# A change to a kernel

A Trainium2 kernel in raw Bass. Each change is traced through the code before it is run; then its result is given, and at the end why.

## The inputs

From the reference program:

~~~python
kernel_name = 'mk_decoder_postln_d2_seqx_r8_49f7e9'
~~~

The reference program's inputs, by name, type and shape:

~~~text
x: float32 [8, 56, 256]
ctx_2048: float32 [8, 1500, 256]
mask_BxS2_ik0: int32 [8, 1500]
L0_attn_Wq: float32 [256, 2048]
L0_attn_bq: float32 [2048]
L0_attn_Wk: float32 [256, 2048]
L0_attn_bk: float32 [2048]
L0_attn_Wv: float32 [256, 2048]
L0_attn_bv: float32 [2048]
L0_attn_Wo: float32 [2048, 256]
L0_attn_bo: float32 [256]
L0_xattn_Wq: float32 [256, 256]
L0_xattn_bq: float32 [256]
L0_xattn_Wkv: float32 [256, 512]
L0_xattn_bkv: float32 [512]
L0_xattn_Wp: float32 [256, 256]
L0_xattn_bp: float32 [256]
L0_ffn_w1: float32 [256, 256]
L0_ffn_w3: float32 [256, 256]
L0_ffn_w2: float32 [256, 256]
L0_ffn_wr: float32 [8, 256]
L1_attn_Wq: float32 [256, 256]
L1_attn_bq: float32 [256]
L1_attn_Wk: float32 [256, 256]
L1_attn_bk: float32 [256]
L1_attn_Wv: float32 [256, 256]
L1_attn_bv: float32 [256]
L1_attn_Wo: float32 [256, 256]
L1_attn_bo: float32 [256]
L1_xattn_Wq: float32 [256, 256]
L1_xattn_bq: float32 [256]
L1_xattn_Wk: float32 [256, 256]
L1_xattn_bk: float32 [256]
L1_xattn_Wv: float32 [256, 256]
L1_xattn_bv: float32 [256]
L1_xattn_Wo: float32 [256, 256]
L1_xattn_bo: float32 [256]
L1_xattn_ln_gamma: float32 [256]
L1_xattn_ln_beta: float32 [256]
L1_xattn_residual_scale: float32 []
L1_ffn_gate_weight: float32 [8, 256]
L1_ffn_gate_up_weights: float32 [8, 352, 256]
L1_ffn_down_weights: float32 [8, 256, 176]
L1_ffn_shared_gate_up: float32 [704, 256]
L1_ffn_shared_down: float32 [256, 352]
~~~

## The kernel

This version passes the check below. Parts that the changes do not touch are left out, as marked.

~~~python
from contextlib import ExitStack
import numpy as np
import concourse.bass as bass
from concourse import mybir
from concourse.alu_op_type import AluOpType as ALU
F32 = mybir.dt.float32
BF16 = mybir.dt.bfloat16
F16 = mybir.dt.float16
I16 = mybir.dt.int16
I32 = mybir.dt.int32
U32 = mybir.dt.uint32
ACT = mybir.ActivationFunctionType
AX = mybir.AxisListType
B, T, D, S = 8, 56, 256, 1500
TOKENS = B * T
TP = 2 * T
TT = TOKENS // TP
C2 = D // 128
KEYS = B * S
KP = 125
KT = KEYS // KP
H = 16
HD = D // H
DH0 = 128
EPS = 1e-5
LN255 = float(np.log(255.0))
MASKED = -1e30
E, F, FS = 8, 176, 352
UNIT = 2 * KP
V_STEP = 2
UNITS = KEYS // UNIT
PAIRS = H // 2
BLOCK = 500
BLOCKS = KEYS // BLOCK
TILES_PER_BLOCK = BLOCK // KP
LAG = 2
PRODUCT_LAG = 2
CUTS = 7
CHUNKS = 4
CHUNK = KEYS // CHUNKS
CHUNK_LOADS = 6
SPLIT_SCALE = 16.0
UNSCALE = 1.0 / (SPLIT_SCALE * SPLIT_SCALE)
ROUND_AT = 1024.0
# ... lines 45 to 50 stand in the diff
        self.held = []
    def sem(self, name):
        self.held.append(self.nc.alloc_semaphore(name))
        return self.held[-1]
    def renew_sems(self):
        with self.nc.Block() as block:
            @block.gpsimd
            def _(pool):
                for sem in self.held:
                    pool.sem_clear(sem)
        for sem in self.held:
            self.nc.release_semaphore(sem)
        self.held = []
    def sems(self, prefix, names):
        return {n: self.sem(f"{prefix}_{n}") for n in names.split()}
def linker(engine, sem, before=0):
    done = [before]
    def link(instruction):
        done[0] += 1
        instruction.then_inc(sem, 1)
        engine.wait_ge(sem, done[0])
    return link
def bcast(ap, shape):
    return ap.broadcast_to(shape)
NORM_SEMS = "var_ready std_ready x_ready xT_psum xT_ready"
def norm_vector(nc, dve, link, k, s, y):
    link(nc.vector.tensor_tensor(k.sum[:], y, k.res[:], ALU.add))
    for t in range(TT):
        last = nc.vector.bn_stats(k.stats[:, t, :], k.sum[:, t, :])
    link(last)
    for t in range(TT):
        last = nc.vector.bn_aggr(k.mv[:, t, :], k.stats[:, t, :])
    last.then_inc(s["var_ready"], 1)
    dve.wait_ge(s["std_ready"], 1)
    link(nc.vector.reciprocal(k.rstd[:], k.std[:]))
    for t in range(TT):
        last = nc.vector.tensor_scalar(k.x_tok[:, t, :], k.sum[:, t, :], k.mv[:, t, 0:1],
                                       k.rstd[:, t:t + 1], ALU.subtract, ALU.mult)
    last.then_inc(s["x_ready"], 1)
def norm_scalar(nc, act, k, s, xT_psum):
    act.wait_ge(s["var_ready"], 1)
    nc.scalar.activation(k.std[:], k.mv[:, :, 1], ACT.Sqrt, bias=EPS).then_inc(s["std_ready"], 1)
# ... lines 93 to 134 left out
def attention_vector(nc, dve, k, s, add_term, sc):
# ... lines 136 to 140 left out
    for g in range(GROUPS + 1):
# ... lines 142 to 150 left out
        if g >= 1:
# ... lines 152 to 156 left out
            nc.vector.tensor_tensor(k.prob[:, i % 2], k.expo[:, i % 2],
                                    bcast(k.row[:, i % 2, 8:12].unsqueeze(2), [TP, 4, TP]),
                                    ALU.mult).then_inc(s["p_ready"], 1)
def attention_scalar(nc, act, k, s, pt, o, place_output):
    for g in range(GROUPS + 3):
        if g < GROUPS:
# ... lines 163 to 165 left out
            for j in range(4):
                last = nc.scalar.activation(k.expo[:, g % 2, j], k.shift[:, g % 2, j], ACT.Exp,
                                            bias=k.row[:, g % 2, j:j + 1],
# ... lines 169 to 181 left out
def attention_buffers(nc, ctx, k):
    buffer = lambda name: ctx.enter_context(nc.sbuf_tensor(f"{name}_{k.phase}", [TP, 2, 4, TP], F32))
    k.shift, k.expo, k.prob, k.probT = buffer("shift"), buffer("expo"), buffer("prob"), buffer("probT")
    k.row = ctx.enter_context(nc.sbuf_tensor(f"row_{k.phase}", [TP, 2, 12], F32))
def layer0_attention(nc, k, d):
    k.phase = "a0"
    with ExitStack() as ctx:
# ... lines 189 to 203 left out
        ps = ctx.enter_context(nc.psum_tensor("a0_ps", [128, 8, 512], F32))
        s = k.sems("a0", "kv_w kv_bias kv_split kv_rows x wqk0 wqk1 wqk2 wqk3 wv wo bias qk_ready q_evac k_evac v_ready v_evac idm mask res y q_pair "
# ... lines 206 to 208 left out
        with nc.Block() as block:
            @block.sync
            def _(sp):
                sp.dma_start(k.x_T[:], d["x_T"].rearrange("(c p) n -> p c n", p=128)).then_inc(s["x"], 16)
                for i in range(4):
                    of = slice(i * 4 * DH0, (i + 1) * 4 * DH0)
                    for n, name in enumerate(("a0_Wq", "a0_Wk")):
                        sp.dma_start(w[:, n, :, of], d[name].rearrange("(c p) n -> p c n", p=128)[:, :, of])\
# ... lines 217 to 304 left out
            def _(act):
                act.dma_start(bqk[:], d["a0_bqk"]).then_inc(s["bias"], 16)
                act.dma_start(bv[:], d["a0_bv"].partition_broadcast(TP)).then_inc(s["bias"], 16)
                act.dma_start(bo[:], d["a0_bo"].partition_broadcast(TP)).then_inc(s["bias"], 16)
                act.dma_start(k.x_tok[:], d["x"].rearrange("(t p) n -> p t n", p=TP)).then_inc(s["bias"], 16)
                act.wait_ge(s["bias"], 64)
                for h in range(H):
                    act.wait_ge(s["qk_ready"], 2 * h + 1)
                    nc.scalar.activation(q_T[:, :, h], ps[:, 2 * (h % 2), 0:TOKENS], ACT.Identity,
                                         bias=bqk[:, 0, h:h + 1]).then_inc(s["q_evac"], 1)
                def place_output(g, bank):
                    h = 4 * (g % 4)
                    return nc.scalar.activation(
                        o_T[:, h:h + 4, (g // 4) * TP:(g // 4 + 1) * TP],
                        bank[:, 0:4 * TP].rearrange("p (j t) -> p j t", j=4), ACT.Copy)
                attention_scalar(nc, act, k, s, pt, o, place_output)
                norm_scalar(nc, act, k, s, ps[:, 0:2, 0:TOKENS])
            @block.vector
            def _(dve):
                link = linker(dve, s["res"])
                dve.wait_ge(s["bias"], 64)
                link(nc.vector.tensor_tensor(k.res[:], k.x_tok[:],
                                             bcast(bo[:].unsqueeze(1), [TP, TT, D]), ALU.add))
                for h in range(H):
                    dve.wait_ge(s["qk_ready"], 2 * h + 2)
                    nc.vector.tensor_scalar(k_T[:, h, :], ps[:, 2 * (h % 2) + 1, 0:TOKENS],
                                            bqk[:, 1, h:h + 1], None, ALU.add).then_inc(s["k_evac"], 1)
                for i in range(TT * 4):
                    t, n = i // 4, i % 4
                    dve.wait_ge(s["v_ready"], i + 1)
                    nc.vector.tensor_tensor(v[:, t, n * 512:(n + 1) * 512], ps[0:TP, 4 + i % 2, :],
                                            bv[:, n * 512:(n + 1) * 512], ALU.add).then_inc(s["v_evac"], 1)
                dve.wait_ge(s["mask"], 1)
                def add_term(g, out, scores):
                    return nc.vector.scalar_tensor_tensor(
                        out, scores[0:TP, 0:4 * TP].rearrange("p (j t) -> p j t", j=4), float(1.0 / np.sqrt(DH0)),
                        bcast(mask[:].unsqueeze(1), [TP, 4, TP]), ALU.mult, ALU.add)
                attention_vector(nc, dve, k, s, add_term, sc)
                dve.wait_ge(s["y"], 1)
                norm_vector(nc, dve, link, k, s, y)
def load_keys(sp, k, pair, chunk):
    at = slice(chunk * CHUNK, (chunk + 1) * CHUNK)
    for side in range(2):
        h = 2 * pair + side
        for j, part in enumerate(K_PARTS):
            if part is not None:
                row = 64 * side + 16 * j
                sp.dma_start(k.kx[row:row + 16, pair % 2, at], k.k_parts[part, h * HD:(h + 1) * HD, at])\
                    .then_inc(k.kx_loaded[pair % 2][chunk], 16)
TIMES = (PAIRS + 1) * BLOCKS + LAG
# ... lines 355 to 361 stand in the diff
def side_halves(T):
    mid, late = BLOCKS + LAG + 1, T - PAIRS * BLOCKS
    if SIDE_FROM <= T < SIDE_FROM + SIDE_EARLY:
        return [4 * (T - SIDE_FROM) + i for i in range(4)]
    if mid <= T < PAIRS * BLOCKS:
        return [4 * SIDE_EARLY + i for i in range(SIDE_MID)
                if T == mid + i * (PAIRS * BLOCKS - mid) // SIDE_MID]
    if 0 <= late < 4 * SIDE_LATE:
        return [4 * (UNITS - SIDE_LATE) + late]
    return []
def folded_pair(T):
    pair, at = divmod(second(T) - BLOCKS - 2, BLOCKS)
    return pair if at == 0 and 0 <= pair < PAIRS - 1 else None
def steps(T):
    scoring, again = T < PAIRS * BLOCKS, 0 <= second(T) < PAIRS * BLOCKS
    sides = side_halves(T)
    for what, i in ORDER:
        if what in ("pair", "one", "mixed") and scoring or what in ("score", "product") and again:
            yield what, i
        if (what, i) == ("pair", 0) and T % BLOCKS == 1 and 0 < T // BLOCKS <= PAIRS:
            yield "maxima", T // BLOCKS - 1
        if (what, i) in SIDE_PLACES and sides:
            yield "side", sides.pop(0)
    if folded_pair(T) is not None:
        yield "fold", folded_pair(T)
def ring_places():
    at, n = {}, 0
    for T in range(TIMES):
        for what, i in steps(T):
            if what in ("pair", "one", "mixed"):
                at[what, T, i] = n
                n += 2 if what == "pair" else 1
            elif what in ("maxima", "side", "fold"):
                at[what, i] = n
                n += 1
    at["fold", PAIRS - 1] = n
    return at
def layer0_cross_attention(nc, k, d):
    with ExitStack() as ctx:
        sb = lambda n, sh, dt=F32: ctx.enter_context(nc.sbuf_tensor(n, sh, dt))
        SLOTS = 6
# ... lines 403 to 405 left out
        kx = k.kx
# ... lines 407 to 437 left out
        ones_row = sb("c0_onesrow", [16, BLOCK], F16)
        top = sb("c0_top", [128, 2, 7, BLOCKS])
        row = sb("c0_row", [128, 3, 7])
        row_parts = sb("c0_rowparts", [128, 2, 7, 3], F16)
        offset = sb("c0_offset", [KP, TOKENS], F16)
        total = sb("c0_total", [KP, 32])
        fold = sb("c0_fold", [128, 2 * (HD + 1)])
        late = lambda np_, at, n: values[0:np_, KT * D // 2 + at:KT * D // 2 + at + n]
        expo = late(KP, 0, 5376).rearrange("p (s a n) -> p s a n", s=SLOTS, a=2)
        probs = late(KP, 5376, 2688).bitcast(F16).rearrange("p (s a n) -> p s a n", s=SLOTS, a=2)
        groups_out = late(128, 8064, 896).rearrange("p (s n) -> p s n", s=2)
        out = late(TP, 8960, 1088).rearrange("p (g t a e) -> p g t a e", g=PAIRS, t=TT, a=2)
        scaled = late(TP, 10048, 1024).rearrange("p (g t a e) -> p g t a e", g=PAIRS, t=TT, a=2)
        inv = late(TP, 11072, PAIRS * TT * 2)
        ctx_rows = late(TP, 11136, 1024).rearrange("p (t n) -> p t n", t=TT)
        ctx_T = late(128, 0, 896).rearrange("p (c n) -> p c n", c=C2)
        v_sums = parts[0:KP].rearrange("p s i c n -> p (s i c n)")[:, 0:6 * 2 * D]\
            .rearrange("p (g a n) -> p g a n", g=6, a=2)
        w = k.sum_all[:, 0:2 * D].rearrange("p (c n) -> p c n", c=C2)
        bias = k.sum_all[0:TP, 2 * D:3 * D]
        side_w = k.shared_w[:].rearrange("p (i c n) -> p i c n", i=2, c=C2)
        side_bk = sb("c0_sidebk", [128, C2])
        side_bv = k.shared_rows
        side_k = k_back_all[:, 0:4 * UNIT].rearrange("p (s c n) -> p s c n", s=2, c=C2)
        side_v = halves_all[0:KP, 0:4 * H * (HD + 1)].rearrange("p (s t h e) -> p s t h e", s=2, t=2, e=HD + 1)
        ps = ctx.enter_context(nc.psum_tensor("c0_ps", [128, 8, 512], F32))
        cs = k.sems("b0", "ones ones_row l0 l1 l2 kv k_max v_unit v_seen v_read k_scale k_inv k_int k_float k_back hi lo kT "
                   "placed stored vlink vzero v_reduced v_scale v_inv v_times v_int v_steps "
                   "q_load q q_link q_halves q_turned q_out q_stored")
        s = k.sems("c0", "side_w side_l0 side_l1 side_st0 side_st1 side_ones qx qx_zero q_mixed kx_ones w const "
                   "given taken rows link scored2 exp rounded vlink pv pv_sb tail ctx ctxT ctxT_sb y "
                   + NORM_SEMS)
        loaded = [cs["l0"], cs["l1"], cs["l2"]]
        ctx_src = d["ctx_T"].rearrange("(c p) n -> p c n", p=128)
        kd = k.k_parts
        turned = ps[:, 6:8, :].bitcast(F16).rearrange("p b (i c j n) -> p b i c j n", i=2, c=C2, j=2)
        q_ps = ps[0:TP, 6:8, :].rearrange("p b (t n) -> p (b t) n", n=D)
        q_turned = ps[:, 6:8, :].bitcast(F16)[:, :, 0:C2 * TOKENS].rearrange("p i (c n) -> p i c n", c=C2)
        side_loaded, side_stored = (s["side_l0"], s["side_l1"]), (s["side_st0"], s["side_st1"])
# ... lines 477 to 483 stand in the diff
                for u in range(IN_LOOP):
                    step(r, u)
                    if (r, u) in after:
                        after[r, u]()
            with engine.Fori(2, ROUNDS) as r:
                for u in range(IN_LOOP):
                    step(r, u)
            flush(ROUNDS)
        def behind(work, r, u, lag):
            if u >= lag:
                work(r, u - lag)
            elif not (isinstance(r, int) and r == 0):
                work(r - 1, u - lag + IN_LOOP)
        def wait_unit(engine, sem, r, u, lag=0, per_unit=1):
            if isinstance(r, int) and r * IN_LOOP + u < lag:
                return
            engine.wait_ge(sem, per_unit * (r * IN_LOOP + (u - lag + 1)))
        with nc.Block() as block:
            @block.sync
            def _(sp):
                def load_unit(m):
                    if m >= 2:
                        sp.wait_ge(s["taken"], place["side", 4 * (m - 2) + 3] + 1)
                    sp.dma_start(rows[:, m % 2], ctx_src[:, :, m * UNIT:(m + 1) * UNIT])\
                        .then_inc(side_loaded[m % 2], 16)
                def max_rows_of_ones(slot):
                    for side in range(2):
                        row = 64 * side + MAX_ROW
                        sp.dma_start(kx[row:row + 16, slot, :].rearrange("p (b n) -> p b n", n=BLOCK),
                                     bcast(ones_row[:].unsqueeze(1), [16, BLOCKS, BLOCK])).then_inc(s["kx_ones"], 16)
                def load(r, u):
                    wait_unit(sp, cs["kv"], r, u, 3)
                    sp.dma_start(rows[:, u % 3], ctx_src[:, :, bass.ds(r * (IN_LOOP * UNIT) + u * UNIT, UNIT)])\
                        .then_inc(loaded[u % 3], 16)
                def store(r, u):
                    if u % 2 == 0:
                        return
                    wait_unit(sp, cs["placed"], r, u)
                    if not (isinstance(r, int) and r == 0 and u == 1):
# ... lines 523 to 567 left out
                def load_projection():
                    sp.wait_ge(cs["v_times"], KT // V_STEP)
                    sp.dma_start(w, d["c0_Wp"].rearrange("(c p) n -> p c n", p=128)).then_inc(s["w"], 16)
                    sp.dma_start(bias, d["c0_bp"].partition_broadcast(TP)).then_inc(s["w"], 16)
                for T in range(TIMES):
                    for part in side_halves(T):
# ... lines 574 to 576 left out
                        sp.wait_ge(s["taken"], place["side", part] + 1)
# ... lines 578 to 596 left out
            def _(pool):
                nc.gpsimd.memset(ones_row[:], 1.0 / UNSCALE).then_inc(cs["ones_row"], 1)
# ... lines 599 to 604 left out
                        bcast(k_scale[:, u % 3, :].rearrange("p (j h) -> p j h", j=2).unsqueeze(3),
                              [KP, 2, H, HD]), ALU.mult).then_inc(cs["k_back"], 1)
                def low(r, u):
                    wait_unit(pool, cs["hi"], r, u)
                    nc.gpsimd.tensor_tensor(halves[:, u % 3, 1], k_back[:, u % 3], halves[:, u % 3, 0],
                                            ALU.subtract).then_inc(cs["lo"], 1)
                def step(r, u):
                    behind(scale_back, r, u, 1)
                    behind(low, r, u, 1)
                def flush(r):
                    behind(scale_back, r, 0, 1)
                    behind(low, r, 0, 1)
                rounds(pool, step, flush)
                for i in range(4):
                    pool.wait_ge(s["const"], i + 1)
                    of = slice((i % 2) * wide, (i % 2 + 1) * wide)
                    nc.gpsimd.affine_select(out=fold[:, of], in_=fold[:, of], compare_op=ALU.not_equal, fill=1.0,
                                            base=-32 * i, pattern=[[-1, wide]], channel_multiplier=1)\
                        .then_inc(s["const"], 1)
                pool.wait_ge(s["const"], 5)
                pool.wait_ge(cs["v_seen"], UNITS)
                nc.gpsimd.partition_all_reduce(v_reduced, v_max, KP, bass.bass_isa.ReduceOp.absmax)\
                    .then_inc(cs["v_reduced"], 1)
                pool.wait_ge(cs["v_inv"], 1)
                link = linker(pool, s["vlink"])
                def sum_values(group):
                    pool.wait_ge(cs["v_steps"], 8 * group + 8)
                    if group == 0:
                        pool.wait_ge(cs["stored"], (UNITS // 2) * 32)
                    tiles = v_steps[:, 16 * group:16 * group + 16, :].rearrange("p (j a) n -> p j a n", a=2)
                    link(nc.gpsimd.tensor_tensor(v_sums[:, group], tiles[:, 0], tiles[:, 1], ALU.add))
                    for j in range(2, 8):
                        link(nc.gpsimd.tensor_tensor(v_sums[:, group], v_sums[:, group], tiles[:, j], ALU.add))
                for i in range(KT // V_STEP):
                    at = v_rows[:, i * V_STEP:(i + 1) * V_STEP, :]
                    nc.gpsimd.tensor_tensor(at, at, bcast(v_inv.unsqueeze(1), [KP, V_STEP, D]), ALU.mult)\
                        .then_inc(cs["v_times"], 1)
                    pool.wait_ge(cs["v_times"], i + 1)
                    if i % 8 == 3 and i > 8:
# ... lines 644 to 650 stand in the diff
            def _(pe):
                pe.wait_ge(cs["ones"], 1)
                def project(r, u):
                    pe.wait_ge(loaded[u % 3], r * 32 + (u // 3 + 1) * 16)
                    wait_unit(pe, cs["k_int"], r, u, 3)
                    wait_unit(pe, cs["v_read"], r, u, 3)
                    for kv in range(2):
                        of = slice(kv * D, (kv + 1) * D)
                        bank = ps[0:KP, 2 * (u % 3) + kv, :]
                        nc.tensor.matmul(bank.rearrange("p (j n) -> p j n", j=2), ones[:],
                                         bcast(bias_rows[:, of].unsqueeze(1), [KP, 2, D]),
                                         start=True, stop=False, skip_group_check=True)
                        for j in range(2):
                            for c in range(C2):
                                last = nc.tensor.matmul(bank[:, j * D:(j + 1) * D],
                                                        rows[:, u % 3, c, j * KP:(j + 1) * KP],
                                                        kv_w[:, c, of], start=False, stop=(c == C2 - 1),
                                                        skip_group_check=True)
                    last.then_inc(cs["kv"], 1)
                def turn(r, u):
                    wait_unit(pe, cs["lo"], r, u)
                    wait_unit(pe, cs["placed"], r, u, 2)
                    for i in range(2):
                        for c in range(C2):
                            for j in range(2):
                                last = nc.tensor.transpose(turned[:, u % 2, i, c, j, 0:KP],
                                                           halves[:, u % 3, i, j, c * 128:(c + 1) * 128],
                                                           k.ident_h[0:KP, 0:KP])
                    last.then_inc(cs["kT"], 1)
                def step(r, u):
                    project(r, u)
                    behind(turn, r, u, 3)
                def query():
                    pe.wait_ge(cs["q_load"], 32)
                    for t in range(TT):
                        for c in range(C2):
                            last = nc.tensor.matmul(q_ps[:, t, :], k.x_T[:, c, t * TP:(t + 1) * TP], q_w[:, c, :],
                                                    start=(c == 0), stop=(c == C2 - 1))
                    last.then_inc(cs["q"], 1)
                def turn_queries():
                    for i in range(2):
                        pe.wait_ge(cs["q_halves"], i + 1)
                        for c in range(C2):
                            for t in range(TT):
                                last = nc.tensor.transpose(q_turned[:, i, c, t * TP:(t + 1) * TP],
                                                           q_halves[:, i, t, c * 128:(c + 1) * 128],
                                                           k.ident_h[0:TP, 0:TP])
                        last.then_inc(cs["q_turned"], 1)
# ... lines 699 to 706 stand in the diff
                        pe.wait_ge(k.kx_loaded[pair % 2][at // (BLOCKS // CHUNKS)],
                                   (pair // 2 + 1) * 16 * CHUNK_LOADS)
                def first(T, t, a, n):
                    pair, at = divmod(T, BLOCKS)
                    of, q0 = slice(64 * a, 64 * a + 64), 64 * a + t * 128
                    nc.tensor.matmul(ring(n)[:, 0:BLOCK], qx[of, pair, q0:q0 + 128],
                                     kx[of, pair % 2, at * BLOCK:(at + 1) * BLOCK],
                                     start=True, stop=True).then_inc(s["given"], 1)
                def both_heads(T, t):
                    n = place["pair", T, t]
                    ring_free(n + 1)
                    first(T, t, 0, n)
                    first(T, t, 1, n + 1)
                def one_head(T, a):
                    n = place["one", T, a]
                    ring_free(n)
                    first(T, 1, a, n)
                def mixed(T):
                    pair, at = divmod(T, BLOCKS)
                    n = place["mixed", T, 0]
                    ring_free(n)
                    nc.tensor.matmul(ring(n)[:, 0:BLOCK], q_mixed[:, pair, :],
                                     kx[:, pair % 2, at * BLOCK:(at + 1) * BLOCK],
                                     start=True, stop=True).then_inc(s["given"], 1)
                def maxima(pair):
                    n = place["maxima", pair]
                    pe.wait_ge(s["rows"], pair + 1)
                    ring_free(n)
                    for t in range(3):
                        nc.tensor.matmul(ring(n)[MAX_ROW:MAX_ROW + 3, t * 128:(t + 1) * 128],
                                         row_parts[:, pair % 2, t, :], k.ident_h[:], start=True, stop=True)
                        nc.tensor.matmul(ring(n)[64 + MAX_ROW:64 + MAX_ROW + 3, 64 + t * 128:64 + (t + 1) * 128],
                                         row_parts[:, pair % 2, 4 + t, :], k.ident_h[:], start=True, stop=True)
                    nc.tensor.matmul(ring(n)[MAX_ROW:MAX_ROW + 3, 384:448], row_parts[:, pair % 2, 3, :],
                                     k.ident_h[:, 0:64], start=True, stop=True)
                    nc.tensor.matmul(ring(n)[64 + MAX_ROW:64 + MAX_ROW + 3, 0:64], row_parts[:, pair % 2, 3, :],
                                     k.ident_h[:, 64:128], start=True, stop=True).then_inc(s["given"], 1)
                def side(part):
                    n = place["side", part]
                    m, kind, half = part // 4, part // 2 % 2, part % 2
                    a = m % 2
                    if part == 0:
                        pe.wait_ge(s["side_w"], 64)
                    if part % 4 == 0:
                        pe.wait_ge(side_loaded[a], (m // 2 + 1) * 16)
                    ring_free(n)
                    for c in range(C2):
                        if kind == 0:
                            last = nc.tensor.matmul(ring(n)[:, 0:UNIT],
                                                    side_w[:, 0, c, half * 128:(half + 1) * 128],
                                                    rows[:, a, c, :], start=(c == 0), stop=(c == C2 - 1))
                        else:
                            last = nc.tensor.matmul(ring(n)[0:KP, 0:D],
                                                    rows[:, a, c, half * KP:(half + 1) * KP],
                                                    side_w[:, 1, c, :], start=(c == 0), stop=(c == C2 - 1))
                    last.then_inc(s["given"], 1)
                def score(n):
# ... lines 764 to 775 stand in the diff
                    pair, at = divmod(b, KT // 2)
                    pe.wait_ge(s["rounded"], 2 * b + 2)
                    if at == 0 and pair > 0:
                        pe.wait_ge(s["pv_sb"], pair)
                    for g in range(4):
                        n = 2 * b + g // 2
                        nc.tensor.matmul(ps[32 * g:32 * g + 32, 3, 0:TOKENS], total[:],
                                         expo[:, n % SLOTS, g % 2, :], start=(at == 0), stop=False,
                                         skip_group_check=True)
                    for g in range(4):
                        n, h = 2 * b + g // 2, 2 * pair + g % 2
                        last = nc.tensor.matmul(ps[32 * g:32 * g + HD, 3, 0:TOKENS],
                                                v_steps[:, n % KT, h * HD:(h + 1) * HD],
                                                probs[:, n % SLOTS, g % 2, :], start=False, stop=True,
                                                skip_group_check=True)
                    if at % 8 == 7:
                        if b == 7:
                            pe.wait_ge(s["vlink"], 7 * (KT // 16))
                        for g in range(4):
                            h = 2 * pair + g % 2
                            last = nc.tensor.matmul(ps[32 * g:32 * g + HD, 3, 0:TOKENS],
                                                    v_sums[:, at // 8, g // 2, h * HD:(h + 1) * HD], offset[:],
                                                    start=False, stop=True, skip_group_check=True)
                    last.then_inc(s["pv"], 1)
                def fold_groups(pair):
                    n = place["fold", pair]
                    pe.wait_ge(s["pv_sb"], pair + 1)
                    ring_free(n)
                    for t in range(TT):
                        last = nc.tensor.matmul(ring(n)[0:TP, t * 2 * wide:(t + 1) * 2 * wide],
                                                groups_out[:, pair % 2, t * TP:(t + 1) * TP], fold[:],
                                                start=True, stop=True)
                    last.then_inc(s["given"], 1)
                pe.wait_ge(s["qx"], 16 * 6)
                pe.wait_ge(s["qx_zero"], 4)
                pe.wait_ge(s["kx_ones"], 32)
                pe.wait_ge(cs["k_int"], UNITS)
                pe.wait_ge(cs["v_read"], UNITS)
                pe.wait_ge(s["q_mixed"], 2)
                for T in range(TIMES):
# ... lines 816 to 822 left out
                    for what, i in steps(T):
                        if what == "pair":
                            both_heads(T, i)
                        elif what == "one":
# ... lines 827 to 833 left out
                        elif what == "score":
                            score(n + i)
                        elif what == "product" and n // 2 + i >= PRODUCT_LAG:
                            product(n // 2 + i - PRODUCT_LAG)
# ... lines 838 to 841 left out
                for b in range(PAIRS * KT // 2 - PRODUCT_LAG, PAIRS * KT // 2):
                    product(b)
# ... lines 844 to 855 left out
            def _(dve):
# ... lines 857 to 923 left out
                def highest(n, pair, tile, at):
                    dve.wait_ge(s["given"], n + 1)
                    nc.vector.tensor_reduce(top[:, pair % 2, tile, at:at + 1], ring(n)[:, 0:BLOCK], AX.X, ALU.max)\
                        .then_inc(s["taken"], 1)
                def last_maximum(pair):
                    T = (pair + 1) * BLOCKS - 1
                    return max(place["mixed", T, 0], place["one", T, 1])
                def cut_maxima(pair, step):
# ... lines 932 to 935 left out
                    elif step == 1:
                        last = nc.vector.tensor_scalar(row[:, 0, :], row[:, 1, :], -UNSCALE, None, ALU.mult)
# ... lines 938 to 944 left out
                def place_maxima(pair):
                    n = place["maxima", pair]
                    dve.wait_ge(s["given"], n + 1)
                    for a in range(2):
                        at = slice(64 * a + MAX_ROW, 64 * a + MAX_ROW + 3)
                        last = nc.vector.tensor_copy(qx[at, pair, :], ring(n)[at, 0:TOKENS])
                    last.then_inc(s["taken"], 1)
# ... lines 952 to 963 left out
                def take_side(part):
# ... lines 965 to 972 left out
                    if kind == 0:
                        last = nc.vector.tensor_scalar(side_k[:, a, half, :], ring(n)[:, 0:UNIT],
                                                       side_bk[:, half:half + 1], None, ALU.add)
                    else:
                        last = nc.vector.tensor_tensor(
                            side_v[:, a, half, :, 0:HD], ring(n)[0:KP, 0:D].rearrange("p (h e) -> p h e", e=HD),
                            side_bv[:].rearrange("p (h e) -> p h e", e=HD), ALU.add)
                    last.then_inc(s["taken"], 1)
                def take_fold(pair):
                    n = place["fold", pair]
                    dve.wait_ge(s["given"], n + 1)
                    nc.vector.tensor_copy(out[:, pair].rearrange("p t a e -> p (t a e)"),
                                          ring(n)[0:TP, 0:TT * 2 * wide]).then_inc(s["taken"], 1)
                for T in range(TIMES):
# ... lines 987 to 990 left out
                    for what, i in steps(T):
# ... lines 992 to 994 left out
                        elif what == "one":
                            highest(place["one", T, i], pair, 1 + 4 * i, at)
# ... lines 997 to 1004 left out
                        if at == 0 and T > 0 and what in ("pair", "one", "mixed"):
                            if cut == 0:
                                dve.wait_ge(s["taken"], last_maximum(pair - 1) + 1)
# ... lines 1008 to 1010 left out
                    if T == PAIRS * BLOCKS:
                        dve.wait_ge(s["taken"], last_maximum(PAIRS - 1) + 1)
# ... lines 1013 to 1015 left out
                dve.wait_ge(s["taken"], place["fold", PAIRS - 1] + 1)
                link = linker(dve, s["tail"])
                dve.wait_ge(s["w"], 32)
                link(nc.vector.tensor_tensor(k.res[:], k.x_tok[:], bcast(bias.unsqueeze(1), [TP, TT, D]),
# ... lines 1020 to 1032 left out
            def _(act):
# ... lines 1034 to 1050 left out
                    if u % 2 == 0 and not (isinstance(r, int) and r == 0):
                        act.wait_ge(cs["stored"], (3 * r + (u // 2) - 2) * 32)
                    nc.scalar.activation(
                        parts[:, slot, :, :, at].rearrange("p i c (j n) -> p (i c) j n", j=2),
                        turned[:, u % 2, :, :, :, 0:KP].rearrange("p i c j n -> p (i c) j n"),
                        ACT.Copy).then_inc(cs["placed"], 1)
                def step(r, u):
                    keep_v(r, u)
                    behind(to_float, r, u, 1)
                    behind(place_keys, r, u, 3)
                    behind(high, r, u, 1)
                def flush(r):
                    for u in range(3):
                        if u == 0:
                            behind(to_float, r, u, 1)
                        behind(place_keys, r, u, 3)
                        if u == 0:
                            behind(high, r, u, 1)
                def take_queries():
                    for i in range(2):
                        act.wait_ge(cs["q_turned"], i + 1)
                        nc.scalar.activation(q_halves_T[:, i], q_turned[:, i], ACT.Copy).then_inc(cs["q_out"], 1)
                rounds(act, step, flush, {(0, 2): take_queries})
                for i in range(KT // V_STEP):
                    act.wait_ge(cs["v_times"], i + 1)
                    if i >= 2:
                        act.wait_ge(cs["v_steps"], i - 1)
                    nc.scalar.activation(v_int[:, i % 2], v_rows[:, i * V_STEP:(i + 1) * V_STEP, :], ACT.Copy)\
                        .then_inc(cs["v_int"], 1)
                    act.wait_ge(cs["v_int"], i + 1)
                    nc.scalar.activation(v_steps[:, i * V_STEP:(i + 1) * V_STEP, :], v_int[:, i % 2], ACT.Copy)\
                        .then_inc(cs["v_steps"], 1)
                act.wait_ge(cs["v_steps"], KT // V_STEP)
                def take_groups(pair):
                    act.wait_ge(s["pv"], (pair + 1) * (KT // 2))
                    if pair >= 2:
                        act.wait_ge(s["taken"], place["fold", pair - 2] + 1)
                    nc.scalar.activation(groups_out[:, pair % 2, :], pv, ACT.Copy).then_inc(s["pv_sb"], 1)
                for n in range(PAIRS * KT):
# ... lines 1090 to 1097 stand in the diff
                act.wait_ge(s["ctxT"], 1)
                nc.scalar.activation(ctx_T, ps[:, 0:2, 0:TOKENS], ACT.Copy).then_inc(s["ctxT_sb"], 1)
                norm_scalar(nc, act, k, s, ps[:, 4:6, 0:TOKENS])
def route_shift(nc, link, k, logits, shifted):
    r = k.route
    link(nc.vector.tensor_reduce(r[:, :, 24], logits, AX.X, ALU.max, negate=True))
    nc.vector.tensor_tensor(r[:, :, 0:8], logits, bcast(r[:, :, 24:25], [TP, TT, E]), ALU.add)\
        .then_inc(shifted, 1)
def route_choose(nc, link, k, gates, normalise, chosen):
    r = k.route
    link(nc.vector.tensor_reduce(r[:, :, 25], r[:, :, 8:16], AX.X, ALU.add))
    link(nc.vector.reciprocal(r[:, :, 26], r[:, :, 25]))
    link(nc.vector.tensor_tensor(r[:, :, 0:8], r[:, :, 8:16], bcast(r[:, :, 26:27], [TP, TT, E]), ALU.mult))
    for t in range(TT):
        last = nc.vector.max(r[:, t, 16:24], r[:, t, 0:8])
    link(last)
    for t in range(TT):
        last = nc.vector.max_index(k.route_at[:, t, :], r[:, t, 16:24], r[:, t, 0:8])
    link(last)
    link(nc.vector.tensor_copy(k.route_idx[:], k.route_at[:]))
    if normalise:
        link(nc.vector.tensor_tensor(r[:, :, 27], r[:, :, 16], r[:, :, 17], ALU.add))
        link(nc.vector.reciprocal(r[:, :, 28], r[:, :, 27]))
        link(nc.vector.tensor_tensor(r[:, :, 16:18], r[:, :, 16:18], bcast(r[:, :, 28:29], [TP, TT, 2]),
                                     ALU.mult))
    for i in range(2):
        to = (r[:, :, 8:16], gates)[i]
        link(nc.vector.tensor_tensor(r[:, :, 29:37], bcast(k.expert[:].unsqueeze(1), [TP, TT, E]),
                                     bcast(k.route_idx[:, :, i:i + 1], [TP, TT, E]), ALU.is_equal))
        link(nc.vector.tensor_tensor(to, r[:, :, 29:37], bcast(r[:, :, 16 + i:17 + i], [TP, TT, E]), ALU.mult))
    nc.vector.tensor_tensor(gates, gates, r[:, :, 8:16], ALU.add).then_inc(chosen, 1)
def layer0_mlp(nc, k, d):
    with ExitStack() as ctx:
        sb = lambda n, sh, dt=F32: ctx.enter_context(nc.sbuf_tensor(n, sh, dt))
        w = sb("f0_w", [128, 3, C2, D])
        wr = sb("f0_wr", [128, C2, E])
        h1 = sb("f0_h1", [128, C2, TOKENS])
        h2 = sb("f0_h2", [TP, TT, D])
        gates = sb("f0_gates", [TP, TT, E])
        mixed = sb("f0_mixed", [128, C2, E])
        y_sb = sb("f0_y", [TP, TT, D])
        ps = ctx.enter_context(nc.psum_tensor("f0_ps", [128, 8, 512], F32))
        s = k.sems("f0", "w layer1 logits shifted exp gates h1 h1_sb h2 h2_sb mixed mixed_sb y link zero iota " + NORM_SEMS)
        logits = ps[0:TP, 0, 0:TT * E].rearrange("p (t e) -> p t e", e=E)
        h2_ps = ps[0:TP, 3:5, :].rearrange("p b (t n) -> p (b t) n", n=D)
        with nc.Block() as block:
# ... lines 1144 to 1189 left out
            def _(act):
                act.wait_ge(s["shifted"], 1)
                nc.scalar.activation(k.route[:, :, 8:16], k.route[:, :, 0:8], ACT.Exp).then_inc(s["exp"], 1)
# ... lines 1193 to 1198 left out
            def _(dve):
# ... lines 1200 to 1205 left out
                dve.wait_ge(s["exp"], 1)
# ... lines 1207 to 1213 left out
def layer1_attention(nc, k, d):
    k.phase = "a1"
    with ExitStack() as ctx:
# ... lines 1217 to 1228 left out
        ps = ctx.enter_context(nc.psum_tensor("a1_ps", [128, 8, 512], F32))
# ... lines 1230 to 1235 left out
        with nc.Block() as block:
# ... lines 1237 to 1294 left out
            def _(act):
                act.wait_ge(s["qk"], 1)
                for c in range(C2):
                    nc.scalar.activation(q_T[:, c, :], ps[:, c, 0:TOKENS], ACT.Identity,
                                         bias=bqk[:, 0, c:c + 1]).then_inc(s["q_sb"], 1)
# ... lines 1300 to 1335 left out
def mask_heads(nc, k, q_heads, q_T):
    for h in range(8):
        last = nc.scalar.activation(q_heads[:, 1, h, :], q_T[:, 1, :], ACT.Copy, scale=k.head_mask[:, h:h + 1])
    return last
def layer1_cross_attention(nc, k, d):
    with ExitStack() as ctx:
# ... lines 1342 to 1352 left out
        sums = sb("c1_sums", [T, 4, H])
# ... lines 1354 to 1356 left out
        ps = ctx.enter_context(nc.psum_tensor("c1_ps", [128, 8, 512], F32))
        s = k.sems("c1", "experts l0 l1 q q_sb q_heads zero attend scored "
                   "clip exp pv link acc_sb turned rows merged ctx_out y rs var2 std2 " + NORM_SEMS)
        loaded = [s["l0"], s["l1"]]
        y = ps[0:TP, 0:2, :].rearrange("p b (t n) -> p (b t) n", n=D)
        def sequences(engine, tile, later=(), at_end=()):
# ... lines 1363 to 1386 left out
        with nc.Block() as block:
# ... lines 1388 to 1403 left out
            def _(pe):
# ... lines 1405 to 1410 left out
                def product(b, parity, i):
                    n = b * TILES + i
                    since(pe, s["exp"], n, 0)
# ... lines 1414 to 1423 left out
                def tile(b, parity, i):
# ... lines 1425 to 1430 left out
                    for c in range(C2):
                        for a in range(2):
                            of, heads = slice(64 * a, 64 * a + 64), slice(4 * a, 4 * a + 4)
                            last = nc.tensor.matmul(
                                ps[0:KP, 2 + 2 * (i % 2) + a, c * 4 * T:(c + 1) * 4 * T].rearrange(
                                    "p (h t) -> p h t", h=4),
                                k_T[of, parity, c, i * KP:(i + 1) * KP], q_heads[of, c, heads, bass.ds(b * T, T)],
                                start=True, stop=True)
                    last.then_inc(s["scored"], 1)
                    if n >= 2:
                        product(*before(n - 2))
# ... lines 1442 to 1455 left out
                sequences(pe, tile, ((4, turn), (7, merge)), (lambda: product(*before(KT - 2)),
                                                              lambda: product(*before(KT - 1))))
# ... lines 1458 to 1465 left out
            def _(act):
                act.wait_ge(s["q"], 1)
                act.wait_ge(s["rs"], 1)
                for c in range(C2):
                    nc.scalar.activation(q_T[:, c, :], ps[:, 2 + c, 0:TOKENS], ACT.Identity, scale=0.25,
                                         bias=bqk[:, 0, c:c + 1]).then_inc(s["q_sb"], 1)
# ... lines 1472 to 1474 left out
                def tile(b, parity, i):
# ... lines 1476 to 1479 left out
                    nc.scalar.activation(probs[:, i % 3], clipped[:, i % 2], ACT.Exp,
                                         scale=attend[:, 0, at], bias=attend[:, 1, at]).then_inc(s["exp"], 1)
# ... lines 1482 to 1488 left out
                nc.scalar.activation(k.std[:], k.mv[:, :, 1], ACT.Sqrt, bias=EPS).then_inc(s["std2"], 1)
                norm_scalar(nc, act, k, s, ps[:, 2:4, 0:TOKENS])
            @block.vector
            def _(dve):
# ... lines 1493 to 1503 left out
                def tile(b, parity, i):
                    n = b * TILES + i
                    since(dve, s["scored"], n, 0)
                    since(dve, s["exp"], n, 2)
# ... lines 1508 to 1558 left out
EC = E * F // 128
# ... lines 1560 to 1598 left out
        at = (n - EC) * 128
        sp.dma_start(wd[0:size(n), n, :], d["f1_Sd"][at:at + size(n), :]).then_inc(loaded, 16)
EXPERT_LOADS = 6 + SC
def layer1_experts(nc, k, d):
    with ExitStack() as ctx:
# ... lines 1604 to 1611 left out
        ps = ctx.enter_context(nc.psum_tensor("f1_ps", [128, 8, 512], F32))
        s = k.sems("f1", "logits shifted exp gates gT gT_sb sel select up silu mid inner down link "
# ... lines 1614 to 1616 left out
        with nc.Block() as block:
# ... lines 1618 to 1632 left out
            def _(pe):
# ... lines 1634 to 1638 left out
                def up(n):
# ... lines 1640 to 1643 left out
                    of = sgu if n >= EC else wgu
                    at = (n - EC if n >= EC else n) * 128
                    for i in range(2):
                        for c in range(C2):
                            last = nc.tensor.matmul(ps[0:size(n), 2 * i + n % 2, 0:TOKENS],
                                                    of[:, i, c, at:at + size(n)], k.x_T[:, c, :],
# ... lines 1650 to 1675 left out
            def _(act):
                act.wait_ge(s["shifted"], 1)
                nc.scalar.activation(k.route[:, :, 8:16], k.route[:, :, 0:8], ACT.Exp).then_inc(s["exp"], 1)
# ... lines 1679 to 1687 left out
                nc.scalar.activation(k.std[:], k.mv[:, :, 1], ACT.Sqrt, bias=EPS).then_inc(s["std_ready"], 1)
            @block.vector
            def _(dve):
# ... lines 1691 to 1694 left out
                dve.wait_ge(s["exp"], 1)
# ... lines 1696 to 1712 left out
def program(nc, k, d, phases=99):
# ... lines 1714 to 1743 left out
    with ExitStack() as cross, ExitStack() as own:
        for n, sublayer in enumerate(sublayers[:phases]):
            if n == 1:
                k.v_scale = cross.enter_context(nc.sbuf_tensor("v_scale", [KP, D], F32))
                k.kx = cross.enter_context(nc.sbuf_tensor("kx", [128, 2, KEYS], F16))
                k.kx_floats = k.kx[:, 1, :].bitcast(F32)
# ... lines 1750 to 1803 left out
~~~

## The check

Each version is built for the chip and then run in the instruction-level simulator with its race detector on. The run must end, and the outputs must be finite and agree with the reference within bounds. A version can fail by a data race, a semaphore race, a deadlock, NaN or inf, wrong values, a read of memory that it has not written, or a refusal by the build. The simulator fills memory that was never written with NaN and refuses most reads of bytes that still belong to an earlier tile.

## Change 1, to the kernel above

~~~diff
--- before.py
+++ after.py
@@ -45,6 +45,7 @@
 K_PARTS = (0, 1, None, 0)
 Q_PARTS = (0, 0, None, 1)
 MAX_ROW = 32
+RING, SCORES = (0, 1, 2, 5), (4, 6, 7)
 class Core:
     def __init__(self, nc, ctx):
         self.nc, self.ctx = nc, ctx
@@ -355,7 +356,7 @@
 SIDE_FROM, SIDE_EARLY, SIDE_LATE = 4, 20, 6
 SIDE_MID = 4 * (UNITS - SIDE_EARLY - SIDE_LATE)
 SIDE_PLACES = ("pair", 0), ("one", 0), ("score", 3), ("one", 1)
-ORDER = (("score", 0), ("score", 1), ("pair", 0), ("product", 0), ("one", 0), ("pair", 2), ("score", 2), ("score", 3),
+ORDER = (("score", 0), ("pair", 0), ("score", 1), ("product", 0), ("one", 0), ("score", 2), ("pair", 2), ("score", 3),
          ("mixed", 0), ("product", 1), ("one", 1))
 def second(T):
     return T - (BLOCKS + LAG)
@@ -477,7 +478,8 @@
         y = ps[0:TP, 2:4, :].rearrange("p b (t n) -> p (b t) n", n=D)
         pv = ps[:, 3, 0:TOKENS]
         place = ring_places()
-        ring = lambda n: ps[:, n % 3, :]
+        ring = lambda n: ps[:, RING[n % len(RING)], :]
+        score_bank = lambda i: ps[0:KP, SCORES[i % len(SCORES)], 0:TOKENS]
         wide = HD + 1
         def rounds(engine, step, flush=lambda r: None, after={}):
             for r in range(2):
@@ -644,7 +646,7 @@
                         sum_values(i // 8 - 1)
                 sum_values(KT // 16 - 1)
                 for n in range(PAIRS * KT):
-                    pool.wait_ge(s["exp"], n + 1)
+                    pool.wait_ge(s["exp"], 2 * n + 2)
                     nc.gpsimd.tensor_scalar(probs[:, n % SLOTS], expo[:, n % SLOTS], ROUND_AT, 1.0,
                                             ALU.add, ALU.mult).then_inc(s["rounded"], 1)
             @block.tensor
@@ -699,8 +701,8 @@
                     pe.wait_ge(cs["q_out"], 2)
                 rounds(pe, step, after={(0, 0): query, (0, 2): turn_queries})
                 def ring_free(n):
-                    if n >= 3:
-                        pe.wait_ge(s["taken"], n - 2)
+                    if n >= len(RING):
+                        pe.wait_ge(s["taken"], n - len(RING) + 1)
                 def keys_loaded(T):
                     pair, at = divmod(T, BLOCKS)
                     if at % (BLOCKS // CHUNKS) == 0:
@@ -764,12 +766,12 @@
                     pair, tile = divmod(n, KT)
                     if tile == 0:
                         pe.wait_ge(s["taken"], place["maxima", pair] + 1)
-                    if n >= 2:
-                        pe.wait_ge(s["exp"], n - 1)
+                    if n >= 1:
+                        pe.wait_ge(s["exp"], 2 * n + 2 - len(SCORES))
                     keys = slice(tile * KP, (tile + 1) * KP)
                     for a in range(2):
                         of = slice(64 * a, 64 * a + 64)
-                        last = nc.tensor.matmul(ps[0:KP, 4 + 2 * (n % 2) + a, 0:TOKENS], kx[of, pair % 2, keys],
+                        last = nc.tensor.matmul(score_bank(2 * n + a), kx[of, pair % 2, keys],
                                                 qx[of, pair, :], start=True, stop=True)
                     last.then_inc(s["scored2"], 1)
                 def product(b):
@@ -1090,8 +1092,9 @@
                     act.wait_ge(s["scored2"], n + 1)
                     if n >= SLOTS:
                         act.wait_ge(s["pv"], (n - SLOTS) // 2 + 1)
-                    nc.scalar.activation(expo[:, n % SLOTS], ps[0:KP, 4 + 2 * (n % 2):6 + 2 * (n % 2), 0:TOKENS],
-                                         ACT.Exp, scale=UNSCALE, bias=LN255).then_inc(s["exp"], 1)
+                    for a in range(2):
+                        nc.scalar.activation(expo[:, n % SLOTS, a], score_bank(2 * n + a), ACT.Exp,
+                                             scale=UNSCALE, bias=LN255).then_inc(s["exp"], 1)
                     if n % KT == 3 and n > KT:
                         take_groups(n // KT - 1)
                 take_groups(PAIRS - 1)
~~~

### Trace

1. Hunks in order.
 - `RING, SCORES = (0, 1, 2, 5), (4, 6, 7)`: two new bank tables.
 - `ORDER`: `("pair", 0)` moves ahead of `("score", 1)`, and `("score", 2)` moves ahead of `("pair", 2)`.
 - `ring` now maps item n to one of four banks. `score_bank(i)` maps half-tile i to bank 4, 6 or 7, shape [125, 448] fp32.
 - Pool waits `s["exp"]` at `2 * n + 2`.
 - `ring_free` waits `taken` from n = 4 on, at n - 3.
 - `score` waits `exp` at `2 * n - 1` from n = 1 on and writes `score_bank(2 * n + a)`.
 - ACT runs two Exp instructions per tile, one increment each.

2. Constants. KEYS = 12000, KT = 96, BLOCKS = 24, PAIRS = 8, SLOTS = 6. Banks 0, 1, 2, 5 serve the ring, 3 serves `pv`, and 4, 6, 7 serve scores. The sets are disjoint and cover all eight. 448 fp32 is 1792 bytes and 500 fp32 is 2000 bytes, so each output fits one 2 KiB bank.

3. Does the new `ORDER` number ring items differently for PE and DVE? Old ring order within a T: pair 0, (maxima, side), one 0, (side), pair 2, (side after score 3), mixed, one 1, (side), (fold). The new list leaves exactly that sequence, because only score entries moved across pairs. `ring_places`, PE and DVE all iterate `steps(T)`, so `place` is unchanged, and `last_maximum`, which takes the greater of mixed and one 1, still holds.

4. Ring reuse. Item n overwrites item n - 4.
 - n = 4: `ring_free(4)` waits `taken` 1, so item 0 was read.
 - n = 7: waits 4, so items 0 to 3 were read.
 - `both_heads` at n calls `ring_free(n + 1)`, which waits n - 2. That covers items to n - 3, the occupant for item n + 1, and n - 4 for item n. With n = 3 it waits 1, covering bank 0 for item 4, while bank 5 for item 3 is fresh.
 The printed DVE consumers increment `taken` once per item, `place_maxima` on its last copy only. The pair call is at omitted lines 992 to 994, which the diff does not touch. VectorE is strict FIFO by the Trainium skill's PSUM page, so the count names the items. The last fold goes through the same function. Reuse is covered.

5. First use of bank 5 by the ring is item 3. Its earlier user is `project` with u % 3 = 2, kv = 1. Before the T loop PE has `pe.wait_ge(cs["k_int"], UNITS)` and `pe.wait_ge(cs["v_read"], UNITS)`, so both halves of the projection banks 0 to 5 have been read. Those two waits also clear bank 4.

6. First use of banks 6 and 7. They held `q_ps`, `turned` and `q_turned`. `q_turned`, and `q_ps` ahead of it, are closed by `pe.wait_ge(cs["q_out"], 2)`. For `turned`, ACT reads and increments `placed`; the store waits on `placed`, and pair 0's keys come from the stored `k_parts`. PE passes `kx_loaded` for all four chunks by T = 18, and the first score is at T = 26. The line between the stores and `load_keys` is left out, but the old tile n = 1 wrote banks 6 and 7 with no `exp` wait, leaning on the same chain. The change moves the write only from n = 1 to n = 0, which sits behind the same waits.

7. Score rotation, half-tile j overwriting j - 3.
 - n = 0: halves 0, 1 in banks 4, 6; no wait, none needed beyond steps 5 and 6.
 - n = 1: halves 2, 3 in banks 7, 4; waits `exp` 1, so half 0 was read from bank 4.
 - n = 2: halves 4, 5 in banks 6, 7; waits 3, so halves 0 to 2 were read.
 - n = 767: halves 1534, 1535; need 1531 and 1532, that is `exp` 1533 = 2·767 - 1.
 The count is exact. Half 2n - 1 may still be read while PE writes halves 2n and 2n + 1; three consecutive indices fall in three banks, so there is no collision.

8. Row tiles. The skill's PSUM page warns that two matmuls from different row tiles into one bank collide. a = 0 uses rows 0 to 63 and a = 1 rows 64 to 127. Within one tile the halves go to different banks. Between tiles, n = 0, a = 0 and n = 1, a = 1 share bank 4, but the `exp` wait of step 7 stands between them. Ring neighbours n and n + 1 are in different banks too, and reuse after four goes through `taken`.

9. ACT side. It waits `s["scored2"]` at n + 1, raised by the a = 1 matmul; matmuls complete in program order by the skill's TensorE page, so a = 0 has landed. Each Exp reads [125, 448] and writes `expo[:, n % SLOTS, a]` of the same shape, with the same scale and bias operands as before. The slot guard `act.wait_ge(s["pv"], (n - SLOTS) // 2 + 1)` precedes both instructions: n = 6 waits 1, which means product 0, having read tiles 0 and 1.

10. Pool waits 2n + 2: for n = 0 that is 2, both halves written; for n = 767 it is 1536, the final total. ACT alone raises `exp` and is FIFO, so no different increments can satisfy an odd or even value. The other printed waits on `exp` in this function are those two; further ones in omitted lines cannot be seen.

11. Can the tighter `exp` wait deadlock? At base n = 4m PE issues score 4m, score 4m+1, product 2m-2, score 4m+2, score 4m+3, product 2m-1.
 - Score 4m+1 needs Exp of tile 4m, which needs `pv` 2m-2, product 2m-3: issued in the T before.
 - Score 4m+2 needs Exp of 4m+1, `pv` 2m-2: issued.
 - Score 4m+3 needs Exp of 4m+2, `pv` 2m-1, product 2m-2: issued just before, and it waits `rounded` 4m-2, tiles up to 4m-3 only.
 - Score 4m needs Exp of 4m-1, `pv` 2m-3: issued.
 No cycle appears.

12. Pair boundary. After tile 99 ACT runs `take_groups(0)`, waiting `pv` 48. Product 47 is 2m-1 with m = 24, issued in the T holding score 99, after it. Score 99 needs only the first half of tile 98. The next `score(100)` waits 199, tile 99's first half, which precedes `take_groups`. Product 48 then waits `pv_sb` 1, which ACT can deliver. For pair ≥ 2, `take_groups` waits fold pair - 2, issued long before.

13. PE blocked in pair 0 between two scores waits only on DVE's `taken`. DVE's printed waits are on `given`, `taken` and earlier work, none on the next score. The fold, which needs ACT, stands at the end of its T, and its `pv_sb` was raised two steps before. That closes the interleaving.

14. Tail banks: `ps[:, 4:6]` for the norm transposes follows `x_ready`, after DVE waited the last fold's `taken` (all ring reads, bank 5 included) and after ACT's `ctxT_sb`, which follows every Exp reading bank 4. `ps[:, 0:2]` and `ps[:, 2:4]` come after the same fold wait.

15. Weighing: no fault found. The riskiest new access is score half 2n + 1 overwriting the bank of half 2n - 2 while ACT still works on the tile; `pe.wait_ge(s["exp"], 2 * n + 2 - len(SCORES))` closes it exactly. Remaining doubt lies in the omitted lines. The forecast is a pass.

Verdict before the run: it passes the check (chance of passing: 90 in 100).

### Result

The version passed the check. It also gave the right result on a Trainium2 chip.

## Why change 1 passed

A near version failed with a data race:

~~~text
PsumBankConflict: PSUM bank conflict (core 0): PE WRITE(c0_ps) and the earlier PE WRITE(c0_ps) both use PSUM bank 4, partitions 0-31, and nothing orders them: the earlier instruction is PE instruction #1599 and engine PE is only synchronized with PE instructions through #1594. PSUM collision: two Tensor Engine matmuls from different row tiles (stationary operands at SBUF partitions 0 and 64, tiling mode 64x128) write the same PSUM bank quadrant (partitions 0-124 and 0-124) without ordering. The PE array runs different row tiles of one tiling mode concurrently; on trn2 this is NRT error 1004 (PSUM_COLLISION) at 4 or more fp32 columns per matmul and silently wrong sums at 1-2 columns.
[cut]
~~~

From that version to this one:

~~~diff
--- before.py
+++ after.py
@@ -357,5 +357,5 @@
 SIDE_MID = 4 * (UNITS - SIDE_EARLY - SIDE_LATE)
 SIDE_PLACES = ("pair", 0), ("one", 0), ("score", 3), ("one", 1)
-ORDER = (("score", 0), ("score", 1), ("pair", 0), ("product", 0), ("one", 0), ("pair", 2), ("score", 2), ("score", 3),
+ORDER = (("score", 0), ("pair", 0), ("score", 1), ("product", 0), ("one", 0), ("score", 2), ("pair", 2), ("score", 3),
          ("mixed", 0), ("product", 1), ("one", 1))
 def second(T):
@@ -767,5 +767,5 @@
                     if tile == 0:
                         pe.wait_ge(s["taken"], place["maxima", pair] + 1)
-                    if n >= 2:
+                    if n >= 1:
                         pe.wait_ge(s["exp"], 2 * n + 2 - len(SCORES))
                     keys = slice(tile * KP, (tile + 1) * KP)
~~~

Three score banks serve two halves per tile, so reuse first comes inside the second tile. Half j goes to `SCORES[j % 3]`: tile 0 fills banks 4 and 6, tile 1 fills 7 and then 4 again. Tile 0's first half uses stationary rows from partition 0; tile 1's second half uses rows from partition 64. The skill's PSUM page says different row tiles must not write one bank at the same time.

The guard `if n >= 1:` makes tile 1 execute `pe.wait_ge(s["exp"], 2 * n + 2 - len(SCORES))`, a wait for 1. ACT's first Exp has then read bank 4, and that Exp itself follows `scored2`, so the earlier matmul has finished.

The near version has the same formula under `if n >= 2:`, so tile 1 skips it. Its message names bank 4, stationary operands at partitions 0 and 64, and an earlier instruction #1599 with PE synchronized only through #1594. The tiles are not named; tiles 0 and 1 are likely, since later reuse is guarded. The `ORDER` move by itself adds no wait on `exp`; the guard without that move was not run.

The trace in hindsight. Step 7 decided it: n = 1 puts halves 2 and 3 in banks 7 and 4 and waits `exp` 1; at n = 767 the wait of 1533 covers halves through 1532. Step 8 named the very pair that the near version leaves unordered, tile 0's a = 0 against tile 1's a = 1 in bank 4, and closed it with that wait. Step 15 ranked the same access as riskiest.

Recounting steps 4, 11 and 12 gives the same values: `taken` n - 2 for a pair, products through 2m - 2 for score 4m + 3, and `pv` 48 after tile 99.

Step 6 rested partly on left-out store and load lines, step 14 on left-out tail lines. The pass settles both for the simulator; the chip run gave the right result.

To carry over. When a bank rotation is shortened so that reuse begins at an earlier tile, recompute the first index at which the guard must fire as well as the awaited count. Also check whether the two writes that share a bank come from different row tiles.
